# A change to a kernel

A Trainium2 kernel in Tile for eight cores. Each change is traced through the code before it is run; then its result is given, and at the end why.

## The inputs

From the reference program:

~~~python
kernel_name = 'mk_recurrent_d1_jaxref_r2_92911a'
~~~

The reference program's inputs, by name, type and shape, before any split over the cores:

~~~text
L0_attn_x: bfloat16 [4, 1024, 1024]
L0_attn_Wq: bfloat16 [1024, 1024]
L0_attn_Wk: bfloat16 [256, 1024]
L0_attn_Wv: bfloat16 [256, 1024]
L0_attn_Wo: bfloat16 [1024, 1024]
L0_ffn_in_gamma: bfloat16 [1024]
L0_ffn_in_beta: bfloat16 [1024]
L0_ffn_agg_w: bfloat16 [1024, 1024]
L0_ffn_agg_b: bfloat16 [1024]
L0_ffn_pn_gamma: bfloat16 [1024]
L0_ffn_pn_beta: bfloat16 [1024]
L0_ffn_d1_w: bfloat16 [1024, 4096]
L0_ffn_d1_b: bfloat16 [4096]
L0_ffn_d2_w: bfloat16 [4096, 1024]
L0_ffn_d2_b: bfloat16 [1024]
L0_ffn_bc_w: bfloat16 [1024, 1024]
L0_ffn_bc_b: bfloat16 [1024]
L0_ffn_gate_w: bfloat16 [1024, 1024]
L0_ffn_gate_b: bfloat16 [1024]
L0_ffn_out_gamma: bfloat16 [1024]
L0_ffn_out_beta: bfloat16 [1024]
~~~

## The kernel

This version passes the check below.

~~~python
import numpy as np
import concourse.bass as bass
import concourse.tile as tile
from concourse import mybir
from concourse.masks import make_identity
from concourse.libnrt import (
    PhysicalAddress,
    get_dma_mask_from_physical,
    logical_to_physical_core_id,
)
F32 = mybir.dt.float32
BF16 = mybir.dt.bfloat16
AF = mybir.ActivationFunctionType
OP = mybir.AluOpType
AX = mybir.AxisListType
ENG = mybir.EngineType
ALL8 = ("core_a", "core_b", "hbm")
GROUPS = [list(range(8))]
def input_shard_spec():
    return {
        "L0_attn_x": (("core_a", "core_b"), None, None),
        "L0_attn_Wq": ("hbm", None),
        "L0_attn_Wk": ("hbm", None),
        "L0_attn_Wv": ("hbm", None),
        "L0_attn_Wo": ("hbm", None),
        "L0_ffn_agg_w": (None, "hbm"),
        "L0_ffn_agg_b": ("hbm",),
        "L0_ffn_d1_w": (None, ALL8),
        "L0_ffn_d1_b": (ALL8,),
        "L0_ffn_d2_w": (ALL8, None),
        "L0_ffn_bc_w": (None, "hbm"),
        "L0_ffn_bc_b": ("hbm",),
        "L0_ffn_gate_w": (None, "hbm"),
        "L0_ffn_gate_b": ("hbm",),
        "L0_ffn_out_gamma": ("hbm",),
        "L0_ffn_out_beta": ("hbm",),
    }
def route(arm, rank):
    lg = arm.logical
    dst = logical_to_physical_core_id(lg - lg % 8 + rank, arm.node_id_4, trn_type="TRN2")
    pa = PhysicalAddress.from_phys(dst)
    return pa, get_dma_mask_from_physical(arm.pa.phys, dst)
def bits(mask):
    return bin(mask).count("1")
def pick(mask, n):
    out, got = 0, 0
    for e in range(16):
        if mask >> e & 1 and got < n:
            out |= 1 << e
            got += 1
    return out
def kernel(tc, ins, outs):
    nc = tc.nc
    out = outs[0]
    i = {k.replace("L0_attn_", "").replace("L0_ffn_", ""): v for k, v in ins.items()}
    i = {k: v[:] for k, v in i.items()}
    x = i["x"]
    x = x.rearrange("b t c -> (b t) c")
    V, S, G, T, SP = nc.vector, nc.scalar, nc.gpsimd, nc.tensor, nc.sync
    eye = nc.inline_tensor(
        np.repeat(np.repeat(np.eye(4, dtype=np.float32), 2, axis=0)[:, None, :], 128, axis=1), name="eye4"
    )
    gat = nc.dram_tensor("gat", [4, 1024, 1024], BF16)
    from contextlib import ExitStack
    with ExitStack() as es:
        pool = lambda name, bufs=1: es.enter_context(tc.sbuf_pool(name=name, bufs=bufs))
        const, work = pool("const"), pool("work", 2)
        pp = es.enter_context(tc.psum_pool(name="ps", bufs=1))
        NC = 4
        r_agg = const.tile([4, 8, 128], BF16, name="r_agg")
        r_d2 = [const.tile([32, 8, 128], BF16, name=f"r_d2_{k}") for k in range(4)]
        yo = [const.tile([128, 4, 256], BF16, name=f"yo{c}") for c in range(NC)]
        r_st = [const.tile([128, 2, 2], F32, name=f"r_st{c}") for c in range(NC)]
        cc = es.enter_context(
            tc.collective(
                replica_groups=GROUPS,
                shared_outs=[r_agg[:]] + [r[:] for r in r_d2] + [t[:] for t in yo] + [t[:] for t in r_st] + [gat[:]],
                sems=5 + 2 * NC + 8,
            )
        )
        s_agg, s_d2, s_st = cc.sems[0], cc.sems[1:5], cc.sems[5 : 5 + NC]
        s_y, s_out = cc.sems[5 + NC : 5 + 2 * NC], cc.sems[5 + 2 * NC : 13 + 2 * NC]
        pid = SP.partition_id()
        h = pid & 1
        xt = const.tile([128, 8, 1024], BF16, name="xt", tag="xt")
        xv = x.rearrange("(t p) c -> p t c", p=128)
        wq_n = const.tile([128, 4, 1024], BF16, name="wq_n", tag="natA")
        wk_n = const.tile([128, 1024], BF16, name="wk_n")
        wv_n = const.tile([128, 1024], BF16, name="wv_n")
        wo_n = const.tile([128, 4, 2, 512], BF16, name="wo_n")
        gw = const.tile([128, 8, 512], BF16, name="gw")
        aw = const.tile([128, 8, 512], BF16, name="aw", tag="natB")
        d1 = const.tile([128, 8, 512], BF16, name="d1")
        d2 = const.tile([128, 4, 1024], BF16, name="d2")
        bw = const.tile([128, 8, 512], BF16, name="bw")
        xh = const.tile([128, 8, 512], BF16, name="xh")
        kp = lambda w: w.rearrange("(k p) o -> p k o", p=128)
        gam = const.tile([128, 512], BF16, name="gam")
        bet = const.tile([128, 512], BF16, name="bet")
        rowv = lambda a: a.rearrange("(o f) -> o f", o=1)
        held = []
        def ld(o, in_):
            d = SP.dma_start(out=o, in_=in_)
            if held:
                tc.add_manual_dep(d.ins, held[0].ins.name, mybir.DependencyInfo(mybir.DependencyClass.Sync, mybir.DependencyReason.DATA), reason="keep the DMA queues short for the send")
            return d
        def load(o, in_, n):
            step = 8 // n
            for k in range(0, 8, step):
                ld(o[:, k : k + step], in_[:, k : k + step])
        def ld_x(t):
            ld(xt[:, t, :], xv[:, t, :])
        xr8 = const.tile([8, 128], BF16, name="xr8")
        ld(xr8[:], x[1023, :].rearrange("(k p) -> k p", p=128))
        load(aw[:], kp(i["agg_w"]), 4)
        ld_x(0)
        ld_x(1)
        ld(wk_n[:], i["Wk"])
        ld_x(2)
        ld_x(3)
        ld(wv_n[:], i["Wv"])
        wqv = i["Wq"].rearrange("(o p) c -> p o c", p=128)
        for o in range(4):
            ld(wq_n[:, o, :], wqv[:, o, :])
        def loads2():
            load(d1[:], kp(i["d1_w"]), 4)
            for o in range(4):
                ld(d2[:, o, :], kp(i["d2_w"])[:, o, :])
            for t in range(4, 8):
                ld_x(t)
        def loads3():
            load(gw[:], kp(i["gate_w"]), 4)
            load(bw[:], kp(i["bc_w"]), 4)
            ld(gb[:], rowv(i["gate_b"]))
            ld(bcb[:], rowv(i["bc_b"]))
            for t in range(0, 8, 2):
                ld(xh[:, t : t + 2, :], xv[:, t : t + 2, bass.ds(h * 512, 512)])
            ld(gam[:], rowv(i["out_gamma"]).broadcast_to([128, 512]))
            ld(bet[:], rowv(i["out_beta"]).broadcast_to([128, 512]))
            wov = i["Wo"].rearrange("(o p) c -> p o c", p=128)
            for o in range(0, 4, 2):
                ld(wo_n[:, o : o + 2, 0, :], wov[:, o : o + 2, bass.ds(h * 512, 512)])
                ld(wo_n[:, o : o + 2, 1, :], wov[:, o : o + 2, bass.ds(512 - h * 512, 512)])
        sel = const.tile([128, 4], F32, name="sel")
        SP.dma_start(out=sel[:], in_=eye[bass.ds(pid, 1), :, :].rearrange("o p f -> (o p) f"))
        prm = const.tile([48, 128], BF16, name="prm")
        row = 0
        at = {}
        for nm in ["in_gamma", "in_beta", "agg_b", "pn_gamma", "pn_beta", "d1_b", "d2_b"]:
            n = i[nm].shape[0] // 128
            S.dma_start(out=prm[row : row + n, :], in_=i[nm].rearrange("(k p) -> k p", p=128))
            at[nm] = (row, n)
            row += n
        gb = const.tile([1, 512], BF16, name="gb")
        bcb = const.tile([1, 512], BF16, name="bcb")
        rowv = lambda a: a.rearrange("(o f) -> o f", o=1)
        nh = const.tile([128, 8], F32, name="nh")
        V.memset(nh[:], -0.5)
        ident = const.tile([128, 128], BF16, name="ident")
        make_identity(nc, ident[:])
        inv_n = const.tile([128, 128], F32, name="inv_n")
        V.memset(inv_n[:], 1.0 / 1024)
        ones_b = const.tile([1, 128], BF16, name="ones_b")
        V.memset(ones_b[:], 1.0)
        m_band0 = const.tile([128, 128], BF16, name="m_band0")
        V.memset(m_band0[:], 1.0)
        G.affine_select(out=m_band0[:], in_=m_band0[:], pattern=[[-1, 128]], compare_op=OP.is_gt, fill=0.0, base=0, channel_multiplier=1)
        G.memset(m_band0[0:4, :], 1.0)
        def ps_s(shape, dt, name):
            return pp.tile(shape, dt, tag="S", bufs=2, name=name)
        def ps_acc(shape, dt, name):
            return pp.tile(shape, dt, tag="acc", bufs=2, name=name)
        def ps_mm(shape, dt, name):
            return pp.tile(shape, dt, tag="mm", bufs=1, name=name)
        alt = {"on": True, "k": 0}
        def ps_b(shape, dt, name):
            alt["k"] ^= 1
            return ps_acc(shape, dt, name) if alt["on"] and alt["k"] else ps_mm(shape, dt, name)
        def ps_ch(shape, dt, name):
            return pp.tile(shape, dt, tag="ch", bufs=1, name=name)
        prmT = const.tile([128, 48], F32, name="prmT")
        def params():
            ptp = ps_s([128, 48], BF16, "ptp")
            T.transpose(ptp[:], prm[:, :], ident[0:48, 0:48])
            V.tensor_copy(out=prmT[:], in_=ptp[:])
        P = lambda nm: prmT[:, at[nm][0] : at[nm][0] + at[nm][1]]
        perblk = lambda a, n: a.rearrange("p (k o) -> p k o", o=1).broadcast_to([128, a.shape[1], n])
        xnT = const.tile([128, 8, 1024], BF16, name="xnT")
        mr = const.tile([128, 8, 2], F32, name="mr")
        flip = [0]
        first_ops = []
        def evac(o, in_):
            flip[0] ^= 1
            if flip[0]:
                V.tensor_copy(out=o, in_=in_)
            else:
                S.copy(out=o, in_=in_)
        def ln_tile(t):
            st = work.tile([128, 2, 6], F32, name="st")
            for k in range(2):
                bn = V.bn_stats(out=st[:, k, :], in_=xt[:, t, k * 512 : k * 512 + 512])
                tc.add_manual_dep(bn.ins, first_ops[0].ins.name, mybir.DependencyInfo(mybir.DependencyClass.NoSync, mybir.DependencyReason.DATA), reason="the chain's start goes first")
            V.bn_aggr(out=mr[:, t, :], in_=st[:])
            V.tensor_scalar(out=mr[:, t, 1:2], in0=mr[:, t, 1:2], scalar1=1e-5, scalar2=None, op0=OP.add)
            G.tensor_tensor(out=mr[:, t, 1:2], in0=mr[:, t, 1:2], in1=nh[:, 0:1], op=OP.pow)
            xn_t = work.tile([128, 1024], BF16, name="xn_t")
            V.tensor_scalar(out=xn_t[:], in0=xt[:, t, :], scalar1=mr[:, t, 0:1], scalar2=mr[:, t, 1:2], op0=OP.subtract, op1=OP.mult)
            ps = ps_s([128, 8, 128], BF16, "tps")
            for k in range(8):
                T.transpose(ps[:, k, :], xn_t[:, k * 128 : k * 128 + 128], ident[:])
            S.copy(out=xnT[:, :, t * 128 : t * 128 + 128], in_=ps[:])
        def w_tr(src, dst):
            ps = ps_s([128, 8, 128], BF16, "tps")
            for k in range(8):
                T.transpose(ps[:, k, :], src(k), ident[:])
            evac(dst, ps[:])
        wkT = const.tile([128, 8, 128], BF16, name="wkT")
        wvT = const.tile([128, 8, 128], BF16, name="wvT")
        wqT = const.tile([128, 8, 4, 2, 64], BF16, name="wqT")
        woT = const.tile([128, 2, 4, 512], BF16, name="woT")
        th2 = const.tile([128, 2, 8, 4], F32, name="th2")
        th = th2[:, 0]
        def chain_ln(t2, n, dst, eps, twice=False):
            V.tensor_tensor(out=t2[:, 1], in0=t2[:, 0], in1=t2[:, 0], op=OP.mult)
            ps = ps_ch([128, 16 * n], F32, "cps")
            T.matmul(ps[:], lhsT=inv_n[:], rhs=t2.rearrange("p a k b -> p (a k b)"), start=True, stop=True)
            sm = work.tile([128, 2, n], F32, name=f"sm_{n}")
            V.tensor_reduce(out=sm[:], in_=ps[:].rearrange("p (a k b) -> p a b k", a=2, k=8), axis=AX.X, op=OP.add)
            m2 = work.tile([128, n], F32, name=f"m2_{n}")
            V.tensor_tensor(out=m2[:], in0=sm[:, 0], in1=sm[:, 0], op=OP.mult)
            if twice:
                V.tensor_tensor(out=m2[:], in0=sm[:, 1], in1=m2[:], op=OP.subtract)
                V.tensor_scalar(out=m2[:], in0=m2[:], scalar1=1.0 + eps[1], scalar2=eps[0] * eps[1], op0=OP.mult, op1=OP.add)
            else:
                V.scalar_tensor_tensor(out=m2[:], in0=sm[:, 1], scalar=eps, in1=m2[:], op0=OP.add, op1=OP.subtract)
            G.tensor_tensor(out=m2[:], in0=m2[:], in1=nh[:, 0:n], op=OP.pow)
            V.tensor_tensor(out=dst, in0=t2[:, 0], in1=sm[:, 0].rearrange("p (o b) -> p o b", o=1).broadcast_to([128, 8, n]), op=OP.subtract)
            return m2
        chain = []
        def stage(gap, cost):
            return lambda f: chain.append((gap, cost, f))
        def stats_mm(t2, n):
            V.tensor_tensor(out=t2[:, 1], in0=t2[:, 0], in1=t2[:, 0], op=OP.mult)
            ps = ps_ch([128, 16 * n], F32, "cps")
            T.matmul(ps[:], lhsT=inv_n[:], rhs=t2.rearrange("p a k b -> p (a k b)"), start=True, stop=True)
            sm = work.tile([128, 2, n], F32, name=f"sm_{n}")
            V.tensor_reduce(out=sm[:], in_=ps[:].rearrange("p (a k b) -> p a b k", a=2, k=8), axis=AX.X, op=OP.add)
            m2 = work.tile([128, n], F32, name=f"m2_{n}")
            V.tensor_tensor(out=m2[:], in0=sm[:, 0], in1=sm[:, 0], op=OP.mult)
            return sm, m2
        bcol = lambda a, k: a.rearrange("p (o b) -> p o b", o=1).broadcast_to([128, k, a.shape[1]])
        xl2 = const.tile([128, 2, 8, 1], F32, name="xl2")
        xz = const.tile([128, 8, 1], F32, name="xz")
        xln = const.tile([128, 8, 1], BF16, name="xln")
        identf = const.tile([128, 128], F32, name="identf")
        G.tensor_copy(out=identf[:], in_=ident[:])
        @stage(0.0, 0.1)
        def _():
            xps = ps_ch([128, 8], BF16, "xps")
            T.transpose(xps[:], xr8[:], ident[0:8, 0:8])
            V.tensor_copy(out=xl2[:, 0, :, 0], in_=xps[:])
        @stage(0.6, 0.2)
        def _():
            sm, m2 = stats_mm(xl2[:], 1)
            V.tensor_tensor(out=m2[:], in0=sm[:, 1], in1=m2[:], op=OP.subtract)
            V.tensor_scalar(out=m2[:], in0=m2[:], scalar1=1.0 + 1e-6, scalar2=1e-11, op0=OP.mult, op1=OP.add)
            G.tensor_tensor(out=m2[:], in0=m2[:], in1=nh[:, 0:1], op=OP.pow)
            V.tensor_tensor(out=xz[:], in0=xl2[:, 0], in1=bcol(sm[:, 0], 8), op=OP.subtract)
            params()
            V.scalar_tensor_tensor(out=xz[:], in0=xz[:], scalar=m2[:, 0:1], in1=perblk(P("in_gamma"), 1), op0=OP.mult, op1=OP.mult)
            first_ops.append(V.tensor_tensor(out=xln[:], in0=xz[:], in1=perblk(P("in_beta"), 1), op=OP.add))
        asb = const.tile([128, 4], F32, name="asb")
        @stage(1.6, 0.8)
        def _():
            aps = ps_ch([128, 4], F32, "aps")
            for m in range(4):
                for k in range(8):
                    T.matmul(aps[:, m : m + 1], lhsT=aw[:, k, m * 128 : m * 128 + 128], rhs=xln[:, k, :], start=k == 0, stop=k == 7)
            V.tensor_tensor(out=asb[:], in0=aps[:], in1=P("agg_b"), op=OP.add)
        atb = const.tile([4, 128], BF16, name="atb")
        @stage(0.4, 0.3)
        def _():
            ats = ps_ch([4, 128], F32, "ats")
            T.transpose(ats[:], asb[:], identf[:])
            V.tensor_copy(out=atb[:], in_=ats[:])
            inc = cc.remote_dma_broadcast_einops(r_agg[:], atb[:], remote_sem=s_agg, repeat="R p f -> S p R f")
            held[:] = [cc.last_trigger]
            loads2()
            held[:] = []
            cc.wait_inc(s_agg, inc, acquire=[r_agg[:]])
        pnb = const.tile([128, 8], BF16, name="pnb")
        d1b = const.tile([128, 4], F32, name="d1b")
        @stage(4.5, 0.3)
        def _():
            tps = ps_ch([128, 8, 4], F32, "thp")
            for r in range(8):
                T.matmul(tps[:, r, :], lhsT=r_agg[:, r, :], rhs=ident[0:4, 0:4], start=True, stop=True)
            V.tensor_copy(
                out=th.rearrange("p (h m) b -> p h m b", h=2),
                in_=tps[:].rearrange("p (b h) m -> p h m b", h=2),
            )
        def chain_step(step):
            tz = work.tile([128, 8, 4], F32, name="tzc")
            tT = work.tile([128, 8, 4], BF16, name="tT")
            rstd = []
            @stage(1.2, 0.25)
            def _():
                sm, m2 = stats_mm(th2[:], 4)
                V.tensor_tensor(out=tz[:], in0=th, in1=bcol(sm[:, 0], 8), op=OP.subtract)
                V.tensor_tensor(out=tT[:], in0=tz[:], in1=perblk(P("pn_gamma"), 4), op=OP.mult)
                V.scalar_tensor_tensor(out=m2[:], in0=sm[:, 1], scalar=1e-6, in1=m2[:], op0=OP.add, op1=OP.subtract)
                G.tensor_tensor(out=m2[:], in0=m2[:], in1=nh[:, 0:4], op=OP.pow)
                V.tensor_tensor(out=th, in0=th, in1=perblk(P("d2_b"), 4), op=OP.add)
                rstd.append(m2)
            if step == 0:
                @stage(0.3, 0.8)
                def _():
                    V.tensor_copy(out=pnb[:], in_=P("pn_beta"))
                    fps = ps_s([128, 4], F32, "fps")
                    for m in range(4):
                        for k in range(8):
                            T.matmul(fps[:, m : m + 1], lhsT=d1[:, k, m * 128 : m * 128 + 128], rhs=pnb[:, k : k + 1], start=k == 0, stop=k == 7)
                    V.tensor_tensor(out=d1b[:], in0=fps[:], in1=P("d1_b"), op=OP.add)
            hg = work.tile([128, 4, 4], BF16, name="hg")
            @stage(1.6, 0.8)
            def _():
                hps = ps_ch([128, 4, 4], F32, "hps")
                for m in range(4):
                    for k in range(8):
                        T.matmul(hps[:, m, :], lhsT=d1[:, k, m * 128 : m * 128 + 128], rhs=tT[:, k, :], start=k == 0, stop=k == 7)
                hs = work.tile([128, 4, 4], F32, name="hs")
                V.tensor_tensor(out=hs[:], in0=hps[:], in1=bcol(rstd[0][:], 4), op=OP.mult)
                V.tensor_tensor(out=hs[:], in0=hs[:], in1=perblk(d1b[:], 4), op=OP.add)
                S.activation(out=hg[:], in_=hs[:], func=AF.Gelu)
            ob = work.tile([32, 128], BF16, name="ob")
            o32 = work.tile([128, 32], BF16, name="o32")
            @stage(2.5, 0.8)
            def _():
                ops = ps_ch([128, 8, 4], F32, "ops")
                for n in range(8):
                    for m in range(4):
                        T.matmul(ops[:, n, :], lhsT=d2[:, m, n * 128 : n * 128 + 128], rhs=hg[:, m, :], start=m == 0, stop=m == 3)
                V.tensor_copy(out=o32[:], in_=ops[:].rearrange("p n b -> p (n b)"))
            @stage(0.5, 0.1)
            def _():
                tp2 = ps_ch([32, 128], BF16, "tp2")
                T.transpose(tp2[:], o32[:], ident[:])
                V.tensor_copy(out=ob[:], in_=tp2[:])
                inc = cc.remote_dma_broadcast_einops(r_d2[step][:], ob[:], remote_sem=s_d2[step], repeat="R p f -> S p R f")
                if step == 0:
                    held[:] = [cc.last_trigger]
                    loads3()
                    held[:] = []
                cc.wait_inc(s_d2[step], inc, acquire=[r_d2[step][:]])
            @stage(4.3, 0.3)
            def _():
                rps = ps_ch([128, 8, 4], F32, "rps")
                for r in range(8):
                    T.matmul(rps[:].rearrange("p n b -> p (n b)"), lhsT=r_d2[step][:, r, :], rhs=ident[0:32, 0:32], start=r == 0, stop=r == 7)
                V.tensor_tensor(out=th, in0=rps[:], in1=th, op=OP.add)
        for step in range(4):
            chain_step(step)
        BCh = const.tile([128, 512], BF16, name="BCh")
        @stage(1.3, 2.4)
        def _():
            tsel = const.tile([128, 8, 4], F32, name="tsel")
            V.tensor_tensor(out=tsel[:], in0=th, in1=sel[:].rearrange("p (o b) -> p o b", o=1).broadcast_to([128, 8, 4]), op=OP.mult)
            town = const.tile([128, 8], F32, name="town")
            V.tensor_reduce(out=town[:], in_=tsel[:], axis=AX.X, op=OP.add)
            trep = const.tile([128, 8, 128], BF16, name="trep")
            V.tensor_copy(out=trep[:], in_=perblk(town[:], 128))
            bps = ps_ch([128, 512], F32, "bps")
            for k in range(8):
                T.matmul(bps[:], lhsT=trep[:, k, :], rhs=bw[:, k, :], start=k == 0, stop=False)
            T.matmul(bps[:], lhsT=ones_b[:], rhs=bcb[:], start=False, stop=True)
            V.tensor_scalar(out=BCh[:], in0=bps[:], scalar1=0.5, scalar2=None, op0=OP.mult)
            clock["bc"] = True
        kT = const.tile([128, 1024], BF16, name="kT")
        qT = const.tile([128, 4, 1024], BF16, name="qT")
        va = const.tile([128, 8, 2, 65], BF16, name="va")
        G.memset(va[:], 1.0)
        vs = const.tile([128, 2, 65], BF16, name="vs")
        G.memset(vs[:], 0.0)
        def parts(alloc, mms, done, cost):
            st = {}
            def unit(j):
                if j == 0:
                    st["ps"] = alloc()
                for f in mms[j : j + 3]:
                    f(st["ps"])
                if j + 3 >= len(mms):
                    done(st["ps"])
            return [(cost * min(3, len(mms) - j), lambda j=j: unit(j)) for j in range(0, len(mms), 3)]
        def proj_k(c):
            return parts(
                lambda: ps_b([128, 512], F32, "kps"),
                [lambda ps, k=k: T.matmul(ps[:], lhsT=wkT[:, k, :], rhs=xnT[:, k, c * 512 : c * 512 + 512], start=k == 0, stop=k == 7) for k in range(8)],
                lambda ps: S.copy(out=kT[:, c * 512 : c * 512 + 512], in_=ps[:]), 0.27)
        def proj_v(c):
            def mm(ps, t):
                for k in range(8):
                    T.matmul(ps[:, t], lhsT=xnT[:, k, (c * 4 + t) * 128 : (c * 4 + t) * 128 + 128], rhs=wvT[:, k, :], start=k == 0, stop=k == 7)
            def done(ps):
                S.copy(out=va[:, c * 4 : c * 4 + 4, :, 0:64], in_=ps[:])
                if c == 0:
                    G.tensor_copy(out=vs[0:4], in_=va[0:4, 0])
            return parts(lambda: ps_b([128, 4, 2, 64], F32, "vps"), [lambda ps, t=t: mm(ps, t) for t in range(4)], done, 0.5)
        def proj_q(c, o):
            return parts(
                lambda: ps_b([128, 512], F32, "qps"),
                [lambda ps, k=k: T.matmul(ps[:], lhsT=wqT[:, k, o, :, :].rearrange("p a d -> p (a d)"), rhs=xnT[:, k, c * 512 : c * 512 + 512], start=k == 0, stop=k == 7) for k in range(8)],
                lambda ps: evac(qT[:, o, c * 512 : c * 512 + 512], ps[:]), 0.27)
        def wq_tr(ob):
            ps = ps_s([128, 8, 128], BF16, "tps")
            for k in range(8):
                T.transpose(ps[:, k, :], wq_n[:, ob, k * 128 : k * 128 + 128], ident[:])
            o0, half = (2 * ob) % 4, ob // 2
            evac(wqT[:, :, o0 : o0 + 2, half, :], ps[:].rearrange("p k (a d) -> p k a d", a=2))
        yn = [const.tile([128, 2, 4, 128], BF16, name=f"yn{c}") for c in range(NC)]
        yT = [const.tile([128, 4, 256], BF16, name=f"yT{c}") for c in range(NC)]
        rl = const.tile([128, NC, 4, 4], F32, name="rl")
        def segments(c):
            t0 = 2 * c
            seg = []
            for kb in range(max(0, t0 - 4), t0 + 2):
                qs = [t for t in (t0, t0 + 1) if kb <= t <= kb + 4]
                seg.append((kb, qs[0], len(qs), False))
            qs = [t for t in (t0, t0 + 1) if t >= 5]
            if qs:
                seg.append((0, qs[0], len(qs), True))
            seg.sort(key=lambda s: -s[2])
            groups = []
            for s in seg:
                for g in groups:
                    if sum(x[2] for x in g) + s[2] <= 4:
                        g.append(s)
                        break
                else:
                    groups.append([s])
            return groups
        def attention(c, o):
            groups = segments(c)
            left = [sum(1 for g in groups for s in g if s[1] <= t < s[1] + s[2]) for t in (2 * c, 2 * c + 1)]
            st = {"begun": False}
            units = []
            def scores(grp):
                n = sum(s[2] for s in grp) * 128
                sc = ps_s([128, 2, 512], F32, "sc")
                pos = 0
                for kb, t0, nt, sink in grp:
                    for e in range(2):
                        T.matmul(sc[:, e, pos : pos + nt * 128], lhsT=kT[e * 64 : e * 64 + 64, kb * 128 : kb * 128 + 128], rhs=qT[e * 64 : e * 64 + 64, o, t0 * 128 : (t0 + nt) * 128], start=True, stop=True)
                    pos += nt * 128
                pt = work.tile([128, 2, 512], BF16, name="pt", bufs=4)
                S.activation(out=pt[:, :, 0:n], in_=sc[:, :, 0:n], func=AF.Exp, scale=0.125)
                pos = 0
                for kb, t0, nt, sink in grp:
                    for t in range(t0, t0 + nt):
                        blk = pt[:, :, pos : pos + 128]
                        if sink:
                            pass
                        elif t == kb:
                            G.affine_select(out=blk, in_=blk, pattern=[[0, 2], [1, 128]], compare_op=OP.is_ge, fill=0.0, base=0, channel_multiplier=-1)
                        elif t == kb + 4 and kb == 0:
                            G.tensor_tensor(out=blk, in0=blk, in1=m_band0[:].rearrange("p (o f) -> p o f", o=1).broadcast_to([128, 2, 128]), op=OP.mult)
                        elif t == kb + 4:
                            G.affine_select(out=blk, in_=blk, pattern=[[0, 2], [-1, 128]], compare_op=OP.is_gt, fill=0.0, base=0, channel_multiplier=1)
                        pos += 128
                st[id(grp)] = pt
            def values(grp, last):
                if not st["begun"]:
                    st["acc"] = ps_acc([128, 2, 2, 65], F32, "acc")
                acc, pt = st["acc"], st[id(grp)]
                pos = 0
                for kb, t0, nt, sink in grp:
                    for t in range(t0, t0 + nt):
                        tt = t - 2 * c
                        left[tt] -= 1
                        for e in range(2):
                            rhs = vs[:, e, :] if sink else va[:, kb, e, :]
                            T.matmul(acc[:, tt, e, :], lhsT=pt[:, e, pos : pos + 128], rhs=rhs, start=not st["begun"], stop=left[tt] == 0, skip_group_check=True)
                            st["begun"] = True
                        pos += 128
                if last:
                    r = rl[:, c, o, :].rearrange("p (t e) -> p t e", t=2)
                    V.reciprocal(out=r, in_=acc[:, :, :, 64])
                    V.tensor_tensor(
                        out=yn[c][:, :, o, :].rearrange("p t (e d) -> p t e d", e=2),
                        in0=acc[:, :, :, 0:64],
                        in1=r.rearrange("p t (e x) -> p t e x", x=1).broadcast_to([128, 2, 2, 64]), op=OP.mult)
            for gi, grp in enumerate(groups):
                n = sum(s[2] for s in grp)
                units.append((0.2 + n * 0.08, lambda grp=grp: scores(grp), 0.1 + n * 0.11, lambda grp=grp, last=gi == len(groups) - 1: values(grp, last)))
            return units
        sl_s = const.tile([128, 6, 128], F32, name="sl_s")
        sl_p = const.tile([128, 6, 128], BF16, name="sl_p")
        sl_t = const.tile([128, 6, 128], BF16, name="sl_t")
        sl_m = const.tile([128, 2], F32, name="sl_m")
        def safe_rows(c, o, t, e):
            kbs = list(range(max(0, t - 4), t + 1)) + ([0] if t >= 5 else [])
            n = len(kbs)
            hd = slice(e * 64, e * 64 + 64)
            ps = ps_s([128, 2, 512], F32, "slps")
            for j, kb in enumerate(kbs):
                T.matmul(ps[:, j // 4, (j % 4) * 128 : (j % 4) * 128 + 128], lhsT=qT[hd, o, t * 128 : t * 128 + 128], rhs=kT[hd, kb * 128 : kb * 128 + 128], start=True, stop=True)
            V.tensor_copy(out=sl_s[:, 0 : min(n, 4), :].rearrange("p j f -> p (j f)"), in_=ps[:, 0, 0 : min(n, 4) * 128])
            if n > 4:
                V.tensor_copy(out=sl_s[:, 4:n, :].rearrange("p j f -> p (j f)"), in_=ps[:, 1, 0 : (n - 4) * 128])
            low = -3.0e38
            for j, kb in enumerate(kbs):
                if kb == t:
                    G.affine_select(out=sl_s[:, j, :], in_=sl_s[:, j, :], pattern=[[-1, 128]], compare_op=OP.is_ge, fill=low, base=0, channel_multiplier=1)
                elif j == 5:
                    G.memset(sl_s[:, j, 4:128], low)
                elif kb == t - 4:
                    f0 = 4 if kb == 0 else 0
                    G.affine_select(out=sl_s[:, j, f0:128], in_=sl_s[:, j, f0:128], pattern=[[1, 128 - f0]], compare_op=OP.is_gt, fill=low, base=f0, channel_multiplier=-1)
            V.tensor_reduce(out=sl_m[:, 0:1], in_=sl_s[:, 0:n, :].rearrange("p j f -> p (j f)"), axis=AX.X, op=OP.max)
            V.tensor_scalar(out=sl_m[:, 0:1], in0=sl_m[:, 0:1], scalar1=-0.125, scalar2=None, op0=OP.mult)
            S.activation(out=sl_p[:, 0:n, :], in_=sl_s[:, 0:n, :], func=AF.Exp, scale=0.125, bias=sl_m[:, 0:1])
            pt = ps_s([128, 6, 128], BF16, "slpt")
            for j in range(n):
                T.transpose(pt[:, j, :], sl_p[:, j, :], ident[:])
            V.tensor_copy(out=sl_t[:, 0:n, :], in_=pt[:, 0:n, :])
            acc = ps_acc([128, 65], F32, "slacc")
            for j, kb in enumerate(kbs):
                T.matmul(acc[:], lhsT=sl_t[:, j, :], rhs=va[:, kb, e, :], start=j == 0, stop=j == n - 1)
            V.reciprocal(out=sl_m[:, 1:2], in_=acc[:, 64:65])
            V.tensor_scalar(out=yn[c][:, t - 2 * c, o, hd], in0=acc[:, 0:64], scalar1=sl_m[:, 1:2], scalar2=None, op0=OP.mult)
        okt = const.tile([128, 2, 64], F32, name="okt")
        okm = const.tile([128, 4], F32, name="okm")
        unsafe = const.tile([1, 4], mybir.dt.int32, name="unsafe")
        flags = {}
        def check_rows(c0, c1):
            n = (c1 - c0) * 16
            r = rl[:, c0:c1].rearrange("p c o k -> p (c o k)")
            V.tensor_scalar(out=okt[:, 0, 0:n], in0=r, scalar1=1e20, scalar2=None, op0=OP.is_le)
            V.scalar_tensor_tensor(out=okt[:, 1, 0:n], in0=r, scalar=1e-30, in1=okt[:, 0, 0:n], op0=OP.is_ge, op1=OP.mult)
            V.tensor_reduce(out=okm[:, c0 : c0 + 1], in_=okt[:, 1, 0:n], axis=AX.X, op=OP.min)
            ps = ps_ch([1, 1], F32, "okps")
            T.matmul(ps[:], lhsT=okm[:, c0 : c0 + 1], rhs=inv_n[:, 0:1], start=True, stop=True)
            V.tensor_scalar(out=unsafe[:, c0 : c0 + 1], in0=ps[:], scalar1=0.1249, scalar2=None, op0=OP.is_lt)
        def guard(c0, c1):
            bad = nc.values_load(unsafe[0:1, c0 : c0 + 1], engines=[ENG.PE, ENG.Activation, ENG.DVE, ENG.Pool], min_val=0, max_val=1)
            with tc.If(bad > 0):
                for c in range(c0, c1):
                    for t in (2 * c, 2 * c + 1):
                        for o in range(4):
                            for e in range(2):
                                safe_rows(c, o, t, e)
        def y_exchange(c):
            ps = ps_s([128, 4, 2, 128], BF16, "yps")
            for o in range(4):
                for t in range(2):
                    T.transpose(ps[:, o, t, :], yn[c][:, t, o, :], ident[:])
            V.tensor_copy(out=yT[c][:], in_=ps[:].rearrange("p o t q -> p o (t q)"))
            for arm in tc.SwitchCoreId([ENG.Pool]):
                pa, mask = route(arm, (arm.logical % 8) ^ 1)
                cc.remote_dma(yo[c][:], yT[c][:], remote_sem=s_y[c], pid=pa.pnc, routing_id=pa.rid, dma_engine_mask=mask)
            cc.wait_inc(s_y[c], 16, acquire=[yo[c][:]])
        uq = const.tile([128, 2, 8, 512], BF16, name="uq", tag="xt")
        u, xq = uq[:, 0], uq[:, 1]
        st2 = const.tile([128, 8, 2], F32, name="st2")
        sg = u
        def gate(t):
            def done(ps):
                S.activation(out=sg[:, t, :], in_=ps[:], func=AF.Tanh, scale=0.5)
                V.tensor_scalar(out=sg[:, t, :], in0=sg[:, t, :], scalar1=1.0, scalar2=None, op0=OP.add)
                V.tensor_scalar(out=xq[:, t, :], in0=xh[:, t, :], scalar1=mr[:, t, 0:1], scalar2=mr[:, t, 1:2], op0=OP.subtract, op1=OP.mult)
                clock["gates"] += 1
            mms = [lambda ps: T.matmul(ps[:], lhsT=ones_b[:], rhs=gb[:], start=True, stop=False)]
            mms += [lambda ps, k=k: T.matmul(ps[:], lhsT=xnT[:, k, t * 128 : t * 128 + 128], rhs=gw[:, k, :], start=False, stop=k == 7) for k in range(8)]
            return parts(lambda: ps_b([128, 512], F32, "gps"), mms, done, 0.27)
        pair = lambda a: a.rearrange("p (o f) -> p o f", o=1).broadcast_to([128, 2, 512])
        def gate_u(t):
            ut = u[:, t : t + 2, :]
            V.tensor_tensor(out=ut, in0=ut, in1=pair(BCh[:]), op=OP.mult)
            for tt in (t, t + 1):
                G.tensor_tensor(out=u[:, tt, :], in0=u[:, tt, :], in1=xq[:, tt, :], op=OP.add)
            for tt in (t, t + 1):
                st = work.tile([128, 6], F32, name="st6")
                V.bn_stats(out=st[:], in_=u[:, tt, :])
                V.bn_aggr(out=st2[:, tt, :], in_=st[:])
        def stats(c):
            s2 = slice(2 * c, 2 * c + 2)
            for arm in tc.SwitchCoreId([ENG.Pool]):
                pa, mask = route(arm, (arm.logical % 8) ^ 1)
                cc.remote_dma(r_st[c][:], st2[:, s2, :], remote_sem=s_st[c], pid=pa.pnc, routing_id=pa.rid, dma_engine_mask=mask)
            cc.wait_inc(s_st[c], 16, acquire=[r_st[c][:]], expected_ns=5000)
            own, oth = st2[:, s2, :], r_st[c]
            V.tensor_tensor(out=mu[:, s2], in0=own[:, :, 0], in1=oth[:, :, 0], op=OP.add)
            V.tensor_scalar(out=mu[:, s2], in0=mu[:, s2], scalar1=0.5, scalar2=None, op0=OP.mult)
            V.tensor_tensor(out=df[:, s2], in0=own[:, :, 0], in1=oth[:, :, 0], op=OP.subtract)
            V.tensor_tensor(out=df[:, s2], in0=df[:, s2], in1=df[:, s2], op=OP.mult)
            V.tensor_tensor(out=rs[:, s2], in0=own[:, :, 1], in1=oth[:, :, 1], op=OP.add)
            V.tensor_scalar(out=rs[:, s2], in0=rs[:, s2], scalar1=0.5, scalar2=1e-6, op0=OP.mult, op1=OP.add)
            V.scalar_tensor_tensor(out=rs[:, s2], in0=df[:, s2], scalar=0.25, in1=rs[:, s2], op0=OP.mult, op1=OP.add)
            G.tensor_tensor(out=rs[:, s2], in0=rs[:, s2], in1=nh[:, 0:2], op=OP.pow)
            V.scalar_tensor_tensor(out=mu[:, s2], in0=mu[:, s2], scalar=-1.0, in1=rs[:, s2], op0=OP.mult, op1=OP.mult)
        mu = const.tile([128, 8], F32, name="mu")
        rs = const.tile([128, 8], F32, name="rs")
        df = const.tile([128, 8], F32, name="df")
        def g_tile(t):
            for tt in (t, t + 1):
                S.activation(out=u[:, tt, :], in_=u[:, tt, :], func=AF.Identity, scale=rs[:, tt : tt + 1], bias=mu[:, tt : tt + 1])
            ut = u[:, t : t + 2, :]
            V.tensor_tensor(out=ut, in0=ut, in1=pair(gam[:]), op=OP.mult)
            V.tensor_tensor(out=ut, in0=ut, in1=pair(bet[:]), op=OP.add)
            tz = work.tile([128, 2, 512], BF16, name="tz", bufs=1)
            S.activation(out=tz[:], in_=ut, func=AF.Tanh)
            V.scalar_tensor_tensor(out=ut, in0=tz[:], scalar=1.0, in1=ut, op0=OP.add, op1=OP.mult)
        osb = const.tile([128, 8, 512], BF16, name="outsb", tag="natB")
        wo_p = const.tile([128, 4, 2, 4, 2, 64], BF16, name="wo_p", tag="natA")
        def wo_tr(ob, s):
            G.tensor_copy(out=wo_p[:, ob, s], in_=wo_n[:, ob, s, :].rearrange("p (a o d) -> p o a d", a=2, d=64))
            ps = ps_b([128, 4, 128], BF16, "wops")
            for o in range(4):
                T.transpose(ps[:, o, :], wo_p[:, ob, s, o, :, :].rearrange("p a d -> p (a d)"), ident[:])
            S.copy(out=woT[:, s, :, ob * 128 : ob * 128 + 128], in_=ps[:])
        def out_proj(t):
            c, tt = t // 2, t % 2
            def done(ps):
                V.tensor_tensor(out=u[:, t, :], in0=ps[:], in1=u[:, t, :], op=OP.mult)
                (V if t >= 6 else G).tensor_tensor(out=osb[:, t, :], in0=u[:, t, :], in1=xh[:, t, :], op=OP.add)
                send_out(t)
            def alloc():
                if tt == 0:
                    g_tile(t)
                return ps_b([128, 512], F32, "sps")
            mms = [
                lambda ps, s=s, o=o: T.matmul(ps[:], lhsT=(yT if s == 0 else yo)[c][:, o, tt * 128 : tt * 128 + 128], rhs=woT[:, s, o, :], start=s == 0 and o == 0, stop=s == 1 and o == 3)
                for s in range(2) for o in range(4)
            ]
            return parts(alloc, mms, done, 0.27)
        def send_out(t):
            rows = slice(t * 128, t * 128 + 128)
            src = osb[:, t, :]
            dst = lambda ap, b, h: ap[b, rows, h * 512 : h * 512 + 512]
            for arm in tc.SwitchCoreId([ENG.Pool, ENG.SP]):
                r = arm.logical % 8
                if r:
                    pa, mask = route(arm, 0)
                    cc.remote_dma(dst(gat, r // 2, r % 2), src, remote_sem=s_out[t], pid=pa.pnc, routing_id=pa.rid, dma_engine_mask=pick(mask, 8))
                else:
                    SP.dma_start(out=dst(out, 0, 0), in_=src)
                    cc.wait_inc(s_out[t], 56, acquire=[gat[:, rows, :]])
                    SP.dma_start(out=dst(out, 0, 1), in_=dst(gat, 0, 1))
                    SP.dma_start(out=out[1:4, rows, :], in_=gat[1:4, rows, :])
        def att(c):
            for o in range(4):
                attention(c, o)
            y_exchange(c)
        COST = {}
        clock = {"t": 0.0, "chain": 0.0, "bc": False, "n": 0, "gates": 0, "u": 0}
        def step_chain(most=99):
            while chain and most and clock["chain"] + chain[0][0] <= clock["t"] + 0.35:
                most -= 1
                gap, cost, f = chain.pop(0)
                f()
                clock["t"] += cost
                clock["chain"] = clock["t"]
        def run(cost, f, *a):
            step_chain()
            if clock["bc"] and 2 * clock["u"] + 2 <= clock["gates"]:
                gate_u(2 * clock["u"])
                stats(clock["u"])
                clock["u"] += 1
            f(*a)
            clock["t"] += COST.get(clock["n"], cost)
            clock["n"] += 1
        def halve():
            V.tensor_scalar(out=gam[:], in0=gam[:], scalar1=0.5, scalar2=None, op0=OP.mult)
            V.tensor_scalar(out=bet[:], in0=bet[:], scalar1=0.5, scalar2=None, op0=OP.mult)
        def mix(att, work_):
            seq, late = [], []
            for cs, fs, cv, fv in att:
                seq.append((cs, fs))
                late.append((cv, fv))
                if len(late) > 2:
                    seq.append(late.pop(0))
            seq += late
            total, work_total = sum(q[0] for q in seq), sum(w[0] for ws in work_ for w in ws)
            done = spent = 0.0
            for ws in work_:
                for j, w in enumerate(ws):
                    run(*w)
                    spent += w[0]
                    ahead = 0.2 if j == len(ws) - 1 else -0.3
                    while seq and done < total * spent / work_total + ahead:
                        q = seq.pop(0)
                        run(*q)
                        done += q[0]
            for q in seq:
                run(*q)
        A = lambda c: [u_ for o in range(4) for u_ in attention(c, o)] + []
        wtr = lambda w_n, dst: (0.9, w_tr, lambda k: w_n[:, k * 128 : k * 128 + 128], dst[:])
        def runs(units):
            for w in units:
                run(*w)
        flat = lambda ls: [w for l in ls for w in l]
        with tc.manual_schedule(engines={ENG.PE}):
            for _ in range(4):
                clock["t"] = clock["chain"] + chain[0][0]
                step_chain(1)
            run(1.0, ln_tile, 0)
            run(1.0, ln_tile, 1)
            run(*wtr(wk_n, wkT))
            run(1.0, ln_tile, 2)
            run(1.0, ln_tile, 3)
            run(*wtr(wv_n, wvT))
            runs(proj_k(0))
            runs(proj_v(0))
            for ob in range(4):
                run(0.7, wq_tr, ob)
            for o in range(4):
                runs(proj_q(0, o))
            alt["on"] = False
            first = [[(0.7, ln_tile, t)] for t in range(4, 8)] + [proj_k(1), proj_v(1)]
            q1 = [proj_q(1, o) for o in range(4)]
            gates = [gate(t) for t in range(8)]
            wt = [[(0.4, wo_tr, ob, s_)] for ob in range(4) for s_ in range(2)]
            first += gates[0:4] + [w for o in range(4) for w in (gates[4 + o], wt[o])]
            outs_ = [out_proj(t) for t in range(8)]
            run(0.0, halve)
            mix(A(0) + A(1), first)
            run(0.1, check_rows, 0, 2)
            runs(q1[0])
            run(0.3, guard, 0, 2)
            run(0.6, y_exchange, 0)
            run(0.6, y_exchange, 1)
            mix(A(2), q1[1:] + wt[4:] + outs_[0:2])
            while chain:
                clock["t"] = max(clock["t"], clock["chain"] + chain[0][0])
                step_chain()
            for _ in range(NC):
                run(0.0, lambda: None)
            mix(A(3), outs_[2:3])
            run(0.1, check_rows, 2, 4)
            alt["on"] = True
            runs(flat(outs_[3:4]))
            run(0.3, guard, 2, 4)
            run(0.6, y_exchange, 2)
            run(0.6, y_exchange, 3)
            runs(flat(outs_[4:8]))
~~~

## The check

Each version is built for the chip and then run in the instruction-level simulator with its race detector on. The run must end, and the outputs must be finite and agree with the reference within bounds. A version can fail by a data race, a semaphore race, a deadlock, NaN or inf, wrong values, a read of memory that it has not written, or a refusal by the build. The simulator fills memory that was never written with NaN and refuses most reads of bytes that still belong to an earlier tile. Tile gives a tile its slot at its first write; tiles of one tag take their slots in the order in which the code first writes them, while other ready work may be reordered; a deadlock over slots is found when the kernel is built. The race detector takes semaphore waits and drains, with what follows from them, as order. Queue order serves between TensorE's matmuls and transposes, except in the row-tile case below; on another engine it does not order a compute instruction's write after an earlier compute instruction's read, whatever the distance. It also counts as data races, when nothing orders them, two engines on one PSUM bank and 32-partition quadrant, reads included; two matmuls from different row tiles of one tiling mode into one bank and quadrant; and two Pool instructions in which different Q7 cores both read or both write the same 16 partitions, the cores being counted from each operand's start partition. A wait on an engine's compute instruction covers its earlier compute instructions. Most reads of SBUF or PSUM bytes last written under another tensor's name are refused, padding included.

## Change 1, to the kernel above

~~~diff
--- before.py
+++ after.py
@@ -496,11 +496,10 @@
         sl_p = const.tile([128, 6, 128], BF16, name="sl_p")
         sl_t = const.tile([128, 6, 128], BF16, name="sl_t")
         sl_m = const.tile([128, 2], F32, name="sl_m")
-        def safe_rows(c, o, t, e):
+        def safe_rows(ps, pt, c, o, t, e):
             kbs = list(range(max(0, t - 4), t + 1)) + ([0] if t >= 5 else [])
             n = len(kbs)
             hd = slice(e * 64, e * 64 + 64)
-            ps = ps_s([128, 2, 512], F32, "slps")
             for j, kb in enumerate(kbs):
                 T.matmul(ps[:, j // 4, (j % 4) * 128 : (j % 4) * 128 + 128], lhsT=qT[hd, o, t * 128 : t * 128 + 128], rhs=kT[hd, kb * 128 : kb * 128 + 128], start=True, stop=True)
             V.tensor_copy(out=sl_s[:, 0 : min(n, 4), :].rearrange("p j f -> p (j f)"), in_=ps[:, 0, 0 : min(n, 4) * 128])
@@ -518,13 +517,12 @@
             V.tensor_reduce(out=sl_m[:, 0:1], in_=sl_s[:, 0:n, :].rearrange("p j f -> p (j f)"), axis=AX.X, op=OP.max)
             V.tensor_scalar(out=sl_m[:, 0:1], in0=sl_m[:, 0:1], scalar1=-0.125, scalar2=None, op0=OP.mult)
             S.activation(out=sl_p[:, 0:n, :], in_=sl_s[:, 0:n, :], func=AF.Exp, scale=0.125, bias=sl_m[:, 0:1])
-            pt = ps_s([128, 6, 128], BF16, "slpt")
             for j in range(n):
                 T.transpose(pt[:, j, :], sl_p[:, j, :], ident[:])
             V.tensor_copy(out=sl_t[:, 0:n, :], in_=pt[:, 0:n, :])
-            acc = ps_acc([128, 65], F32, "slacc")
+            acc = ps[:, 1, 256:321]
             for j, kb in enumerate(kbs):
-                T.matmul(acc[:], lhsT=sl_t[:, j, :], rhs=va[:, kb, e, :], start=j == 0, stop=j == n - 1)
+                T.matmul(acc, lhsT=sl_t[:, j, :], rhs=va[:, kb, e, :], start=j == 0, stop=j == n - 1)
             V.reciprocal(out=sl_m[:, 1:2], in_=acc[:, 64:65])
             V.tensor_scalar(out=yn[c][:, t - 2 * c, o, hd], in0=acc[:, 0:64], scalar1=sl_m[:, 1:2], scalar2=None, op0=OP.mult)
         okt = const.tile([128, 2, 64], F32, name="okt")
@@ -537,17 +535,19 @@
             V.tensor_scalar(out=okt[:, 0, 0:n], in0=r, scalar1=1e20, scalar2=None, op0=OP.is_le)
             V.scalar_tensor_tensor(out=okt[:, 1, 0:n], in0=r, scalar=1e-30, in1=okt[:, 0, 0:n], op0=OP.is_ge, op1=OP.mult)
             V.tensor_reduce(out=okm[:, c0 : c0 + 1], in_=okt[:, 1, 0:n], axis=AX.X, op=OP.min)
+        def check_all(c0):
             ps = ps_ch([1, 1], F32, "okps")
             T.matmul(ps[:], lhsT=okm[:, c0 : c0 + 1], rhs=inv_n[:, 0:1], start=True, stop=True)
             V.tensor_scalar(out=unsafe[:, c0 : c0 + 1], in0=ps[:], scalar1=0.1249, scalar2=None, op0=OP.is_lt)
         def guard(c0, c1):
             bad = nc.values_load(unsafe[0:1, c0 : c0 + 1], engines=[ENG.PE, ENG.Activation, ENG.DVE, ENG.Pool], min_val=0, max_val=1)
             with tc.If(bad > 0):
+                ps, pt = ps_s([128, 2, 512], F32, "slps"), ps_ch([128, 6, 128], BF16, "slpt")
                 for c in range(c0, c1):
                     for t in (2 * c, 2 * c + 1):
                         for o in range(4):
                             for e in range(2):
-                                safe_rows(c, o, t, e)
+                                safe_rows(ps, pt, c, o, t, e)
         def y_exchange(c):
             ps = ps_s([128, 4, 2, 128], BF16, "yps")
             for o in range(4):
@@ -722,23 +722,24 @@
             first += gates[0:4] + [w for o in range(4) for w in (gates[4 + o], wt[o])]
             outs_ = [out_proj(t) for t in range(8)]
             run(0.0, halve)
+            one = lambda c, f, *a: [(c, f) + a]
             mix(A(0) + A(1), first)
-            run(0.1, check_rows, 0, 2)
+            run(0.0, check_rows, 0, 2)
             runs(q1[0])
-            run(0.3, guard, 0, 2)
-            run(0.6, y_exchange, 0)
-            run(0.6, y_exchange, 1)
-            mix(A(2), q1[1:] + wt[4:] + outs_[0:2])
+            mix(A(2), [q1[1], one(0.1, check_all, 0), q1[2], one(0.5, guard, 0, 2), one(0.6, y_exchange, 0), q1[3], one(0.6, y_exchange, 1)] + wt[4:] + outs_[0:2])
+            run(0.0, check_rows, 2, 3)
             while chain:
                 clock["t"] = max(clock["t"], clock["chain"] + chain[0][0])
                 step_chain()
             for _ in range(NC):
                 run(0.0, lambda: None)
-            mix(A(3), outs_[2:3])
-            run(0.1, check_rows, 2, 4)
+            mix(A(3), [outs_[2][:2], one(0.1, check_all, 2), outs_[2][2:], one(0.5, guard, 2, 3), one(0.6, y_exchange, 2), outs_[3]])
+            run(0.0, check_rows, 3, 4)
             alt["on"] = True
-            runs(flat(outs_[3:4]))
-            run(0.3, guard, 2, 4)
-            run(0.6, y_exchange, 2)
+            runs(outs_[4])
+            run(0.1, check_all, 3)
+            runs(outs_[5][:2])
+            run(0.5, guard, 3, 4)
             run(0.6, y_exchange, 3)
-            runs(flat(outs_[4:8]))
+            runs(outs_[5][2:])
+            runs(flat(outs_[6:8]))
~~~

### Trace

1. The diff, hunk by hunk.
 - `safe_rows(ps, pt, c, o, t, e)`: the two PSUM tiles become arguments, and the per-call `ps_s(... "slps")` goes.
 - The per-call `ps_s(... "slpt")` and `ps_acc(... "slacc")` go. `acc = ps[:, 1, 256:321]` is a view in the second bank of `ps`.
 - `check_rows` is split. The cross-partition matmul and the write of `unsafe` become `check_all(c0)`, tag `ch`.
 - `guard` makes `ps` (tag `S`) and `pt` (tag `ch`) once inside the `If`.
 - The driver moves check, guard and exchange into the `mix` lists. Chunks 2 and 3 get separate checks at (2,3) and (3,4). `outs_[3]`, `outs_[4]` and `outs_[5]` move or are split around them.

2. PSUM space. `S` is 2 slots of 4 KiB (4 banks), `acc` 2 banks, `mm` 1, `ch` 1: 8 banks in all. The new `slpt` is 6*128*2 = 1536 B, inside the one bank that `bps` already sets for `ch`. The total is unchanged.

3. Does the `acc` view overlap scores? Scores for j=4 and j=5 use `ps[:, 1, 0:256]`. Columns 256..320 are apart and the output stays in one bank (columns ≤ 512). `acc` is an AP of [128, 65], so `acc[:, 64:65]` and `matmul(acc, ...)` are legal. The first matmul has `start=j == 0`; the Trainium skill's PSUM page says this clears written-bits over the whole bank, not data. The scores in that bank were single start/stop matmuls with no group open, and VectorE copied them into `sl_s` before the chain to `sl_t` could produce the lhsT. No group is broken.

4. Row tiles: e=0 and e=1 contract partitions 0-63 and 64-127, and now share one `ps`. Can two row tiles write one bank together? Within a call `hd` is constant. Between calls, the next scores into bank 0 must wait for the VectorE copy of `ps[:, 0, ...]`, which itself waited for the previous scores. Bank 1 is last read by `V.reciprocal` and `V.tensor_scalar` on `acc`, after the K=128 matmuls. The K=128 `acc` matmuls follow scores through `sl_s`, `sl_p`, `pt`, `sl_t`. Every change of row tile therefore crosses a VectorE wait on the same tile. No bank race there.

5. `pt`: the transposes write BF16 blocks of 128 elements, even and aligned. The read is `pt[:, 0:n, :]`, exactly the n blocks written in that call. The next call's transposes wait for that copy. `sl_t` and `sl_p` are used as before.

6. Slots at the guard. In the second mix `alt["on"]` is False, so projections use `mm`, and an attention accumulator may be open in `acc`. The guard takes only `S` and `ch`. Each earlier `sc` is released by its own Exp, issued in the same `scores` unit, so an `S` slot comes free without anything after the guard. `ch` was last `okps`, read by the `V.tensor_scalar` that writes `unsafe`, which precedes `values_load`. Chain stages allocate and consume their `ch` tile inside one stage. In the tail, `outs_[5][:2]` leaves a tile open in `acc` or `mm`; the guard touches neither. No slot cycle.

7. Do attention scores now run before the query columns they read? For c=2, `segments` gives groups of n=4, 4, 3: scores cost .52, .52, .44, values .54, .54, .43, total 4*2.99 = 11.96. The work total is 6.48 + .1 + .5 + 1.2 + 1.6 + 4.32 = 14.2, ratio .842. `seq` runs s1 s2 s3 v1 s4 v2 s5 v3 s6 v4 s7 ..., so s4 comes at done 2.02, s7 at 5.01, s10 at 8.00.
 - During `q1[1]`, spent is at most 1.62 before its last unit: limit 1.06, so no s4. s4 goes after the check: 2.26*.842+.2 = 2.10.
 - Before `q1[2]` ends, spent is 3.88: limit 2.97; far below 5.01.
 - Before `q1[3]` ends, spent is 7.14: limit 5.71; below 8.00.
 `qT` chunk 1 for each o is written before its scores are traced. `q1[0]` is run before the mix.

8. Guard operands. `check_rows(0, 2)` follows all of A(0)+A(1) and writes `okm[:, 0:1]`; `check_all(0)` writes `unsafe[:, 0:1]`; `guard(0, 2)` loads that column. The later pairs are columns 2 and 3: `check_rows(2, 3)` after A(2), `check_rows(3, 4)` after A(3), each with n=16 over its own `rl` chunk. Column 3 of `okm` and `unsafe` is now written before it is read. If all 128 rows are good the mean term is 128/1024 = .125, not below .1249.

9. Exchanges before their consumers. `y_exchange(0)` and `(1)` precede `outs_[0:2]` in the work list, and `outs_[2]`, `outs_[3]` come in the next mix. `y_exchange(2)` is inside mix A(3), before `outs_[4]`. `y_exchange(3)` precedes `outs_[5][2:]` and `outs_[6:8]`; `outs_[5]` reads c=2 only. Each c keeps its own `yn`, `yT`, `yo` and `s_y[c]`, one use each, so the count of 16 is untouched. All cores issue the same order of exchanges.

10. Does `g_tile(0)` still follow `stats(0)`? The runs before mix A(2) cost 21.4 + 28.0 + 11.2 = 60.6 on top of t=4.0, plus about 10.1 of chain cost up to its last stage: near 74.7, then `q1[0]` adds 2.16. The chain's last stage is due near 60.6 without delays. Its bookings up to the end of the first mix are untouched by the diff. After it, each `run` issues one `gate_u` and `stats`, and four are due before `outs_[0]`. Even a chain slipping into mix A(2) has q1, guard, exchange, wt and attention units, well over 10 time units, before `outs_[0]`. The last `stats` are therefore traced before their `g_tile`.

11. List shapes. `one(0.1, check_all, 0)` gives `[(0.1, check_all, 0)]`, which `run(*w)` unpacks. `outs_[2][:2]` has two units and `[2:]` one, from 8 matmuls by threes; the single `mm` tile stays open across `check_all`, which uses `ch`. No later `mm` allocation falls inside that gap: only `check_all` and attention units come there.

12. Weighing. The riskiest new access is the shared `ps` with `acc` in its second bank, closed by the VectorE reads between every two uses. The next is the mixed order of `q1` against s4, s7 and s10, closed by the counts in step 7. No fault was found; some doubt stays over conditional blocks amid open accumulations. The forecast is that it passes.

Verdict before the run: it passes the check (chance of passing: 86 in 100).

### Result

The version passed the check.

## Why change 1 passed

A near version deadlocked:

~~~text
concourse.bass_interp.DeadlockException: Deadlock detected!
Tile slacc_7893 (needed by I-7868, BassTileConditionalBlock from kernel.py::546) is waiting for a slot of tag 'acc' of pool 'ps' (bufs=2); only 1 of that tag's slots is held (by acc_7838), but this control-flow block can't start until as many are free as its body uses.
If the tiles on a line above must be live at the same time, raise bufs= for their tag or give some of them another tag.
Core 0, ins I-8413, InstMatmult from kernel.py::481 deadlocked waiting for instruction I-7868, BassTileConditionalBlock from kernel.py::546 to start in instruction I-8413
[cut]
~~~

From that version to this one (the hunks that bear on the fault; 2 others are left out):

~~~diff
--- before.py
+++ after.py
@@ -519,11 +518,10 @@
             V.tensor_scalar(out=sl_m[:, 0:1], in0=sl_m[:, 0:1], scalar1=-0.125, scalar2=None, op0=OP.mult)
             S.activation(out=sl_p[:, 0:n, :], in_=sl_s[:, 0:n, :], func=AF.Exp, scale=0.125, bias=sl_m[:, 0:1])
-            pt = ps_s([128, 6, 128], BF16, "slpt")
             for j in range(n):
                 T.transpose(pt[:, j, :], sl_p[:, j, :], ident[:])
             V.tensor_copy(out=sl_t[:, 0:n, :], in_=pt[:, 0:n, :])
-            acc = ps_acc([128, 65], F32, "slacc")
+            acc = ps[:, 1, 256:321]
             for j, kb in enumerate(kbs):
-                T.matmul(acc[:], lhsT=sl_t[:, j, :], rhs=va[:, kb, e, :], start=j == 0, stop=j == n - 1)
+                T.matmul(acc, lhsT=sl_t[:, j, :], rhs=va[:, kb, e, :], start=j == 0, stop=j == n - 1)
             V.reciprocal(out=sl_m[:, 1:2], in_=acc[:, 64:65])
             V.tensor_scalar(out=yn[c][:, t - 2 * c, o, hd], in0=acc[:, 0:64], scalar1=sl_m[:, 1:2], scalar2=None, op0=OP.mult)
~~~

The easiest place to break is the conditional block in `guard`, now run twice in the middle of a `mix`. The near version's message states the deciding rule: a control-flow block cannot start until as many slots of a tag are free as its body uses.

There each `safe_rows` call made `acc = ps_acc([128, 65], F32, "slacc")`, so the body took both slots of `acc`. The message shows one slot held by acc_7838 and InstMatmult I-8413 waiting for the block.

The likely site is `guard(2, 3)`. By the costs, work spent before it is 2.26 of 5.52, so attention may run to 5.41 of 12.72. That passes the fourth values unit, which starts at 4.74 and opens the accumulator for `o=1`; its other matmuls follow the block in PE's manual schedule. Each side waits for the other.

Now `acc = ps[:, 1, 256:321]` takes no slot of `acc`. The body needs one `S` tile and one `ch` tile. Earlier scores are released by their Exp, and `okps` by the write of `unsafe`, all issued before the block. Columns 256 to 320 lie clear of scores in 0 to 255 of that bank. In the original kernel the guards ran outside the mixes, with every attention accumulator closed.

On a chip. No chip run of this version is shown, and a pass in the simulator leaves that open.

The trace in hindsight. The forecast was right. Step 6 decided it: "the guard takes only `S` and `ch`", so an accumulator still open costs the block nothing. 

Recounting gives the same 11.96, 14.2, 2.02, 5.01 and 8.00 in step 7, and 60.6 and 74.7 in step 10. Step 6 left open whether an accumulator is held at the guard. By the costs it is closed at `guard(0, 2)`, where attention stands at 4.03 after the third values unit, and open at `guard(2, 3)`.

The pass settles the closing doubt about slots for conditional blocks amid open accumulations for this schedule.

To carry over. When a conditional block moves between the first and last matmul of an open accumulator, count the slots its body uses per tag against those still held by work queued after the block. A view of a tile the block already owns adds no slot, if its columns are free.
